# A change to a kernel

A Trainium2 kernel in raw Bass for eight cores. Each change is traced through the code before it is run; then its result is given, and at the end why.

## The inputs

From the reference program:

~~~python
kernel_name = 'mk_sandwich_d1_jaxref_2048_ee11a4'
def setup_inputs(seed: int = 0):
    np.random.seed(seed)
    _w = jnp.asarray
    def _L0_attn_setup():
        import jax, jax.numpy as jnp
        import numpy as np
        B, T, C = (4, 4096, 2048)
        def _scan_op(a, bb):
            g_i, v_i = a
            g_j, v_j = bb
            return (g_j * g_i, g_j * v_i + v_j)
        key = jax.random.key(seed)
        k1, k2 = jax.random.split(key)
        x = jax.random.normal(k1, (B, T, C), dtype=jnp.float32)
        W = jax.random.normal(k2, (2 * C, C), dtype=jnp.float32) * (1.0 / np.sqrt(C))
        b = jnp.zeros((2 * C,), dtype=jnp.float32)
        return {'x': x, 'W': W, 'b': b}
    _L0_attn_in = _L0_attn_setup()
    def _L0_ffn_setup():
        import jax, jax.numpy as jnp
        import numpy as np
        B, S, D, H = (8, 4096, 2048, 5120)
        def ternarize_weight(w):
            abs_mean = jnp.maximum(jnp.mean(jnp.abs(w)), 1e-05)
            thr = 0.7 * abs_mean
            one = jnp.ones((), dtype=w.dtype)
            q = jnp.where(w > thr, one, jnp.where(w < -thr, -one, jnp.zeros((), dtype=w.dtype)))
            return w + jax.lax.stop_gradient(q * abs_mean - w)
        key = jax.random.key(seed)
        k1, k2, k3 = jax.random.split(key, 3)
        x = jax.random.normal(k1, (B, S, D), dtype=jnp.float32)
        w_fc = jax.random.normal(k2, (H, D), dtype=jnp.float32) / np.sqrt(D).astype(np.float32)
        w_proj = jax.random.normal(k3, (D, H), dtype=jnp.float32) / np.sqrt(H).astype(np.float32)
        return {'x': x, 'w_fc': w_fc, 'w_proj': w_proj}
    _L0_ffn_in = _L0_ffn_setup()
    _d = {
        "L0_attn_x": _L0_attn_in["x"],
        "L0_attn_W": _L0_attn_in["W"],
        "L0_attn_b": _L0_attn_in["b"],
        "L0_ffn_w_fc": _L0_ffn_in["w_fc"],
        "L0_ffn_w_proj": _L0_ffn_in["w_proj"],
    }
    _x0 = _d["L0_attn_x"]
    _d["L0_attn_x"] = jax.random.normal(jax.random.fold_in(jax.random.key(seed), 1), (16, 2048, 2048), dtype=_x0.dtype)
    del _x0
    return _d
~~~

## The kernel

This version passes the check below. Parts that the changes do not touch are left out, as marked.

~~~python
import collections
import contextlib
import numpy as np
import concourse.bass as bass
import concourse.mybir as mybir
from concourse.bass_utils import run_bass_kernel_spmd
F32 = mybir.dt.float32
BF16 = mybir.dt.bfloat16
FP8 = mybir.dt.float8e4
AF = mybir.ActivationFunctionType
ALU = mybir.AluOpType
AX = mybir.AxisListType
T, C, D, H = 4096, 2048, 4096, 5120
SEQ = 2048
EPS = 1e-5
P = 128
KC = C // P
NP = C // P
CHA = 256
NA = T // CHA
TA = CHA // P
CHF = 512
NF = T // CHF
TF = CHF // P
HT = H // P
NCB = C // 512
HG = 2
NW = 5
NST = 4
NPC = 5
HH = HT // 2
NS = 14
NZ = 7
QDT = FP8
NX = 4
NHT = 21
AHEAD = 9
K2, T2 = KC // 2, CHF // 2
NPR = T // P // 2
NW_IN = NP * 4
BELOW = 1.0 - 2.0 ** -24
class Passed:
    def __init__(self, e):
        self.e, self.at = e, {}
    def wait_ge(self, sem, value):
        if self.at.get(sem.name, 0) < value:
            self.at[sem.name] = value
            self.e.wait_ge(sem, value)
class Work:
    def __init__(self):
        self.order, self.nth, self.count = [], {}, collections.Counter()
    def do(self, what, *at):
        self.count[what] += 1
        self.nth[(what, *at)] = self.count[what]
        self.order.append((what, *at))
    def mark(self, what, *at):
        self.count[what] += 1
        self.nth[(what, *at)] = self.count[what]
    def __call__(self, what, *at):
        return self.nth[(what, *at)]
    def has(self, what, *at):
        return (what, *at) in self.nth
PRODUCTS = (
# ... lines 64 to 69 left out
    (6, (((2, 2), "add", 1),)),
)
SEVEN = (
    (5, ((1, 2), (1, 1)), (), ()),
    (2, ((2, 1), (2, 2)), (), ()),
    (3, (), (((1, 2), "add"), ((2, 2), "rsub")), ((1, 2),)),
    (1, (), (((1, 1), "rsub"), ((2, 2), "add")), ()),
    (7, (), (((1, 1), "add"),), ()),
    (4, (), (((1, 1), "add"), ((2, 1), "add")), ((1, 1), (2, 1))),
    (6, (), (((2, 2), "sub"),), ((2, 2),)),
)
ROW_SUMS = {5: (11, 12, ALU.add), 7: (12, 22, ALU.subtract), 2: (21, 22, ALU.add), 6: (21, 11, ALU.subtract),
            1: (11, 22, ALU.add)}
def hidden_at(k, j):
    n = k * NP + j
    return NHT + n if n < NX else (n - NX) % NHT
def plan():
    w = Work()
    do, mark = w.do, w.mark
    ring, size = [0], [4]
    last = {}
    w.bank, w.bank_before = {}, {}
    def take_bank(*u):
        n = ring[0] % size[0]
        ring[0] += 1
        w.bank[u], w.bank_before[u] = n, last.get(n)
        last[n] = u
# ... lines 97 to 109 left out
    def w_load():
        for n in range(NW_IN):
            if n + NW - 1 < NW_IN and n:
                do("w_in", n + NW - 1)
            do("w_cast", n)
            if n % 2:
                yield
    phase, half = [""], [False]
    slabs = [0]
    def slab_ahead(n, of):
        while slabs[0] < of + min(n + 3, 2 * HT):
            do("slab_in", slabs[0])
            slabs[0] += 1
    def abs_pass(s):
        phase[0] = "abs"
        for n in range(2 * HT):
            slab_ahead(n, s * 320 // 2)
            do("abs", s, n)
            yield
    def mean_abs(s):
        do("mean_sum", s)
        yield
        yield
        yield
        take_bank("mean_mm", s)
        do("mean_mm", s)
        yield
        do("mean_thr", s)
# ... lines 138 to 140 left out
        phase[0] = "tern"
# ... lines 142 to 156 left out
        phase[0] = "tern"
# ... lines 158 to 173 left out
    def gemm1(k, j):
        take_bank("gemm1", k, j)
        do("gemm1", k, j)
    def trans(k, tt, pairs):
        for j in pairs:
            do("trans", k, tt, j)
    def back_do(k, parts):
        for p in parts.split():
            what = {"x": "res_in", "s": "stats2", "t": "join", "q": "stats3", "n": "norm3"}[p[0]]
            do(what, k, int(p[1]))
            if what == "join":
                for b in range(4, 8):
                    last[b] = ("join", k, int(p[1]))
    BACK = {3: "s0", 4: "t0", 5: "q0", 7: "s1 n0", 8: "x1", 11: "t1", 12: "q1", 14: "n1"}
    def back_slot(k, j):
        if j < 3:
            trans(k, 0, [12 + j])
        back_do(k, BACK.get(j, ""))
    def back_late(k, j):
        if j == 2:
            trans(k, 0, [15])
        if j == 5:
            trans(k, 1, range(NP))
# ... lines 197 to 199 left out
    def take_z(*u):
        i = nz[0] % NZ
        nz[0] += 1
        w.z[u], w.z_before[u] = i, z_last.get(i)
        z_last[i] = u
    def take_hst(*u):
        i = nhst[0] % NST
        nhst[0] += 1
        w.hst[u] = i
        mark("hst%d" % i, *u)
        return i
    def fc(q, ht):
        take_bank("fc", q, ht)
        take_z("fc", q, ht)
        if ht % HG == 0:
            take_hst("fc", q, ht)
        mark("fin", "fc", q, ht)
        do("fc", q, ht)
        if ht % HG:
            do("h_store", "fc", q, ht - 1)
    def seven(q, g):
        take_hst("seven", q, g, 1)
        take_hst("seven", q, g, 2)
        done = {1: 0, 2: 0}
        for m, puts, adds, ends in SEVEN:
            take_bank("seven", q, g, m)
            for rc in puts:
                take_z("seven", q, g, rc)
                mark("put", q, g, rc)
            for rc, _ in adds:
                mark("add", q, g, rc, m)
            for rc in ends:
                mark("fin", "seven", q, g, rc)
            do("seven", q, g, m)
            for r, _ in ends:
                done[r] += 1
                if done[r] == 2:
                    do("h_store", "seven", q, g, r)
            yield
    def chunk_stored(q):
        w.stored[q] = {i: w.count["hst%d" % i] for i in range(NST)}
    w.slot, w.slot_after, slot_free = {}, {}, []
    w.sums, nsum = {}, [0]
    w.y_before, y_last = {}, {}
    def a_in(p, r, c):
        i, after = slot_free.pop(0)
        w.slot[p, r, c], w.slot_after[p, r, c] = i, after
        mark("slot%d" % i, p, r, c)
        do("a_in", p, r, c)
    def a_sum(p, m):
        w.sums[p, m] = nsum[0]
        nsum[0] += 1
        do("a_sum", p, m)
    def prod(p, m):
        for c in range(2):
            take_bank("prod", p, m, c)
            mark("prod_mm", p, m, c)
            for (r, h), how, end in dict(PRODUCTS)[m]:
                u = ("y_set" if how == "set" else "y_add", p, r, h, c, m)
                mark(*u)
                w.y_before[u] = y_last.get((r, h, c))
                y_last[r, h, c] = u
                if end:
                    mark("y_stat", p, r, h, c)
        do("prod", p, m)
# ... lines 265 to 294 left out
    def step(g, n=1):
        for _ in range(n):
            if next(g, "end") == "end":
                return
    def drain(g):
        for _ in g:
            pass
# ... lines 302 to 306 left out
    WL = w_load()
# ... lines 308 to 316 left out
    ROWS = rows()
# ... lines 318 to 343 left out
    PREP = prep_fc()
    for k in range(2, NA):
        end = k == NA - 1
# ... lines 347 to 378 left out
    def prep_two(rate):
        owed[0] += rate
        while owed[0] >= 1.0:
            owed[0] -= 1.0
            step(PREP2)
        if half[0]:
            step(PREP2)
    for ht in range(HT):
        if ht < NP:
            back_slot(NA - 1, ht)
        if ht in (15, 21, 27, 33):
# ... lines 390 to 399 left out
    chunk_stored(0)
    size[0], ring[0] = 8, 0
    plain = list(range(NS, HH)) + list(range(HH + NS, HT))
    FIRST = 2
    for q in range(1, NF):
        end = q == NF - 1
        if end:
            drain(PREP2)
        do("t_make", q)
        if q == 1:
            for g in range(HT - 30, NS):
                do("wx_place", g)
        for ht in plain[:FIRST]:
            fc(q, ht)
        for g in range(0, NS, 2):
            for n, _ in enumerate(seven(q, g)):
                if not end and n < 6:
                    prep_two(0.34 if phase[0] == "abs" else 0.28)
        if end:
            slot_free += [(i, [("seven", q, NS - 2, 6)]) for i in range(3)]
            a_in(0, 1, 1)
            do("w7_in", 3)
            a_in(0, 2, 2)
            a_in(0, 1, 2)
            for m in (1, 5, 7):
                do("w7_in", m)
        for n, ht in enumerate(plain[FIRST:]):
            if not end:
                if n == 0:
                    for tt in range(TF):
                        do("x3_in", q + 1, tt)
                if n < 8:
                    prep_two(1.6 if phase[0] == "abs" else 0.97)
            elif n == 6:
                do("w7_in", 4)
            fc(q, ht)
        chunk_stored(q)
# ... lines 437 to 444 left out
def build_program():
    nc = bass.Bass("TRN2", target_bir_lowering=False)
    x_d = nc.dram_tensor("x", [T // P, P, C], F32, kind="ExternalInput").ap()
    w_d = nc.dram_tensor("W", [NP, 2, 2, P, 8 * P], F32, kind="ExternalInput").ap()
    bT_d = nc.dram_tensor("bT", [P, D // P], F32, kind="ExternalInput").ap()
    wfc_d = nc.dram_tensor("wfc", [HT, 2, P, 8 * P], F32, kind="ExternalInput").ap()
    wpj_d = nc.dram_tensor("wpj", [2, HH, 2, P, 2 * 512], F32, kind="ExternalInput").ap()
    id32_d = nc.dram_tensor("id32", [P, P], F32, kind="ExternalInput").ap()
    out_d = nc.dram_tensor("out", [T // P, P, C], F32, kind="ExternalOutput").ap()
    x1_d = nc.dram_tensor("x1_s", [T // P, P, C], F32).ap()
    qfc_d = nc.dram_tensor("qfc_s", [HT, P, KC * P], QDT).ap()
    xh_d = nc.dram_tensor("xh_s", [T // P, P, C], BF16).ap()
    w7_d = nc.dram_tensor("w7_s", [7, P, 2, HH, 512], QDT).ap()
    h_d = nc.dram_tensor("h_s", [T // P, P, HT * P], BF16).ap()
    est = contextlib.ExitStack()
    sem = lambda n: est.enter_context(nc.semaphore(n))
    sems = lambda n, k: [sem(f"{n}{i}") for i in range(k)]
    with est:
        def sb(stack, n, s, d):
            return stack.enter_context(nc.sbuf_tensor(n, s, d))
# ... lines 465 to 467 left out
        def columns(name, names, w):
            t = sb(est, name, [P, w * len(names)], F32)
            return {n: t[:, w * i:w * i + w] for i, n in enumerate(names)}
# ... lines 471 to 498 left out
        cf = contextlib.ExitStack()
        wx1 = sb(cf, "wx1", [P, 4, 3, 1024], QDT)
        sb(cf, "gap2", [P, 12 * 1024], FP8)
        hst_b = [sb(cf, f"hst_b{i}", [P, TF, HG, P], BF16) for i in range(NST)]
        wx2 = sb(cf, "wx2", [P, 1, 3, 1024], QDT)
        cf.close()
        sb(est, "below", [P, 39 * 1024], FP8)
        psA = [est.enter_context(nc.psum_tensor(f"psA{i}", [P, 512], F32)) for i in range(4)]
        psB = est.enter_context(nc.psum_tensor("psB", [P, 2048], F32))
        banks = [t[:, :] for t in psA] + [psB[:, i * 512:(i + 1) * 512] for i in range(4)]
# ... lines 509 to 518 left out
        rf = contextlib.ExitStack()
        xn1T0 = sb(rf, "xn1T0", [P, KC, CHF], BF16)
        zb = [sb(rf, f"zb{i}", [P, CHF], F32) for i in range(NZ)]
        wq = sb(rf, "wq", [P, HT, KC * P], QDT)
        xn1T1 = sb(rf, "xn1T1", [P, KC, CHF], BF16)
        q4 = [sb(rf, f"q4_{i}", [P, 4, 512], QDT) for i in range(2)]
        q5 = [sb(rf, f"q5_{i}", [P, 5, 512], QDT) for i in range(2)]
        tx = sb(rf, "tx", [P, KC // 2, CHF // 2], BF16)
        wx0 = sb(rf, "wx0", [P, 9, 3, 1024], QDT)
        rf.close()
        xn1T = [xn1T0, xn1T1]
        wx = [t[:, g] for t, n in ((wx0, 9), (wx1, 4), (wx2, 1)) for g in range(n)]
        rh = contextlib.ExitStack()
        sb(rh, "gap3", [P, 126 * 1024], FP8)
        hst_a = [sb(rh, f"hst_a{i}", [P, TF, HG, P], BF16) for i in range(NST)]
# ... lines 534 to 551 left out
        d_const, d_xin, d_xs, d_xh = sem("d_const"), sem("d_xin"), sem("d_xs"), sem("d_xh")
        d_w, d_slab, d_turn, d_turn1 = sems("d_w", NW), sems("d_slab", 3), sems("d_turn", 2), sem("d_turn_row1")
        d_xr, d_x1, d_q, d_wq = sems("d_xr", 2), sems("d_x1", 2), sems("d_q", 3), sems("d_wq", 10)
        d_x3, d_hs, d_q7, d_w7 = sems("d_x3", 2), sems("d_hs", NST), sems("d_q7", 2), sems("d_w7", 7)
        d_pc, d_xb, d_out = sems("d_pc", NPC), sems("d_xb", 2), sems("d_out", 2)
        s_gemm1, s_trans, s_mean_mm, s_fc, s_seven, s_prod = map(sem, (
            "s_gemm1", "s_trans", "s_mean_mm", "s_fc", "s_seven", "s_prod"))
# ... lines 559 to 565 left out
        s_fin, s_put, s_add, s_wx_make, s_wx_place, s_xsum = map(sem, (
            "s_fin", "s_put", "s_add", "s_wx_make", "s_wx_place", "s_xsum"))
        s_a_sum, s_y_set, s_y_add, s_y_stat, s_stats4, s_rs4, s_shift4, s_out = map(sem, (
            "s_a_sum", "s_y_set", "s_y_add", "s_y_stat", "s_stats4", "s_rs4", "s_shift4", "s_out"))
        w = plan()
        LAST_SEVEN = ("seven", NF - 1, NS - 2, 6)
        DONE_W = 2 * NP
        def cast_sem(n):
            return (s_wgate, s_wvalue)[n // 2 % 2], n // 4 * 2 + n % 2 + 1
        def xin_nth(n):
            return n if n else 1
        def turn_nth(n):
            return sum((m // 2 - n // 2) % 2 == 0 for m in range(n + 1) if m != 1)
        def xr_nth(k, tt):
            return TA * k + tt if k else 1
        def rows_buf(k, tt):
            return (xr2, 1) if (k, tt) == (0, 1) else (xr, 0)
        def slab_of(m):
            return (NW_IN + m) % 3
        def x3_landed(q):
            return 16 * TF * (q // 2 + 1)
        def operand(q, m):
            x, o = xn1T[q % 2], xn1T[(q + 1) % 2]
            quarter = lambda t, r, c: t[:, (r - 1) * K2:r * K2, (c - 1) * T2:c * T2]
            return {3: quarter(o, 1, 1), 1: quarter(o, 1, 2), 7: quarter(o, 2, 1), 4: quarter(o, 2, 2),
                    6: tx[:, :, :], 5: quarter(x, 2, 2), 2: quarter(x, 1, 1)}[m]
        X_SUMS = ((3, (1, 2), (2, 2), ALU.subtract), (1, (1, 1), (2, 2), ALU.add), (7, (2, 1), (2, 2), ALU.add),
                  (4, (2, 1), (1, 1), ALU.subtract), (6, (1, 1), (1, 2), ALU.add))
        XSUM_NTH = {m: n + 1 for n, (m, _, _, _) in enumerate(X_SUMS)}
        def wq_of(g, r, c):
            return wq[:, g + HH * (r - 1), (c - 1) * K2 * P:c * K2 * P]
        def fc_weight(g, m, ct):
            c = slice(ct * P, (ct + 1) * P)
            if m in (1, 5, 2):
                return wx[g][:, {1: 0, 5: 1, 2: 2}[m], c]
            return wq_of(g, *{3: (1, 1), 4: (2, 2), 7: (1, 2), 6: (2, 1)}[m])[:, c]
        def hidden(k, j, a, b):
            i = hidden_at(k, j)
            return hTr[:, i, a:b] if i < NHT else hTx[:, i - NHT, a:b]
        def hst_of(q, i):
            return (hst_b if q else hst_a)[i]
        def y_at(r, h, c):
            return y[r - 1][:, ((h - 1) * 2 + c) * 512:((h - 1) * 2 + c + 1) * 512]
        def rows_of(p, rc):
            return pc[w.slot[p, rc // 10, rc % 10]]
        def rows_landed(p, rc):
            i = w.slot[p, rc // 10, rc % 10]
            return d_pc[i], 16 * w("slot%d" % i, p, rc // 10, rc % 10)
        def pj_half(n):
            return q4[(n // 2) % 2][:, 2 * (n % 2):2 * (n % 2) + 2, :].rearrange("p a n -> p (a n)")
        with nc.Block() as block:
            @block.sync
            def _(e):
                p = Passed(e)
                for what, *at in w.order:
# ... lines 621 to 684 left out
                    elif what == "x3_in":
                        q, tt = at
                        n = q * TF + tt
                        p.wait_ge(d_xh, 16 * w("norm3", n // TA, n % TA))
                        if q < 2:
                            p.wait_ge(s_gemm1, w("gemm1", NA - 1, (1, NP - 1)[q]))
                        else:
                            p.wait_ge(s_seven, w("seven", q - 1, NS - 2, 6))
                        e.dma_start(out=xn1T[q % 2][:, :, tt * P:(tt + 1) * P], in_=xh_d[n],
                                    transpose=True).then_inc(d_x3[q % 2], 16)
                    elif what == "w7_in":
                        m, = at
                        p.wait_ge(s_seven, w(*LAST_SEVEN))
                        if m in (4, 2, 6):
                            p.wait_ge(s_fc, w("fc", NF - 1, HH - 1 if m == 4 else HT - 1))
                        if m == 6:
                            p.wait_ge(s_fin, 2 * w.count["fin"])
                        p.wait_ge(d_q7[0], 16 * HT)
                        p.wait_ge(d_q7[1], 16 * HT)
# ... lines 704 to 739 left out
            def _(e):
                p = Passed(e)
                def bank_empty(*u):
                    if w.bank_before[u] is None:
                        return
                    what, *at = w.bank_before[u]
                    if what == "gemm1":
                        p.wait_ge(s_gates, 2 * w("scan", *at))
                    elif what == "mean_mm":
                        p.wait_ge(s_mean_thr, 3 * at[0] + 1)
                    elif what == "join":
                        p.wait_ge(s_join, 2 * w("join", *at))
                    elif what == "fc":
                        p.wait_ge(s_fin, 2 * w("fin", "fc", *at) - 1)
                    elif what == "seven":
                        q, g, m = at
                        puts, adds = next((a, b) for n, a, b, _ in SEVEN if n == m)
                        if adds:
                            p.wait_ge(s_add, w("add", q, g, adds[-1][0], m))
                        else:
                            p.wait_ge(s_put, w("put", q, g, puts[-1]))
                    elif what == "prod":
                        a, m, c = at
                        (r, h), how, _ = dict(PRODUCTS)[m][-1]
                        if how == "set":
                            p.wait_ge(s_y_set, w("y_set", a, r, h, c, m))
                        else:
                            p.wait_ge(s_y_add, w("y_add", a, r, h, c, m))
                for what, *at in w.order:
# ... lines 769 to 796 left out
                    elif what == "fc":
# ... lines 798 to 800 left out
                        p.wait_ge(d_wq[ht // 4], 16)
                        p.wait_ge(d_x3[q % 2], x3_landed(q))
                        for ct in range(KC):
                            mm = e.matmul(bank, wq[:, ht, ct * P:(ct + 1) * P], xn1T[q % 2][:, ct, :],
                                          start=(ct == 0), stop=(ct == KC - 1))
                        mm.then_inc(s_fc, 1)
                    elif what == "seven":
                        q, g, m = at
                        bank = banks[w.bank["seven", q, g, m]]
                        bank_empty("seven", q, g, m)
                        if m in XSUM_NTH:
                            p.wait_ge(s_xsum, 5 * (q - 1) + XSUM_NTH[m])
                        p.wait_ge(s_wx_place, 2 * w("wx_place", g + 1))
                        for s in range(2):
                            for ct in range(K2):
                                mm = e.matmul(bank[:, s * T2:(s + 1) * T2], fc_weight(g + s, m, ct),
                                              operand(q, m)[:, ct, :], start=(ct == 0), stop=(ct == K2 - 1))
                        mm.then_inc(s_seven, 1)
                    elif what == "prod":
                        a, m = at
# ... lines 821 to 835 left out
            def _(e):
                p = Passed(e)
                def row_stats(s_done, first, src, st, mv, ve, scaled):
                    for j in range(4):
                        e.bn_stats(st[:, 6 * j:6 * j + 6], src[:, 512 * j:512 * j + 512]).then_inc(s_done, 1)
                    p.wait_ge(s_done, first + 4)
                    p.wait_ge(*scaled)
                    e.bn_aggr(mv, st[:, :]).then_inc(s_done, 1)
                    p.wait_ge(s_done, first + 5)
                    e.tensor_scalar(out=ve, in0=mv[:, 1:2], scalar1=EPS, scalar2=None, op0=ALU.add).then_inc(s_done, 1)
                    e.tensor_scalar(out=mv[:, 0:1], in0=mv[:, 0:1], scalar1=-1.0, scalar2=None,
                                    op0=ALU.mult).then_inc(s_done, 1)
                for what, *at in w.order:
# ... lines 849 to 939 left out
                    elif what == "pj_sum":
# ... lines 941 to 952 left out
                        e.tensor_tensor(out=q5[k][:, 4, :], in0=q4[k][:, 0, :], in1=q4[k][:, 3, :],
                                        op=ALU.add, saturate=False).then_inc(s_pj_sum, 1)
                    elif what == "wx_make":
                        g, = at
                        p.wait_ge(d_wq[g // 4], 16)
                        p.wait_ge(d_wq[(g + HH) // 4], 16)
                        p.wait_ge(s_trans, w.count["trans"])
                        p.wait_ge(s_gemm1, w.count["gemm1"])
                        p.wait_ge(s_scan, w.count["scan"])
                        p.wait_ge(s_norm1, w.count["norm1"])
                        for i in range(3):
                            p.wait_ge(d_q[i], 16 * ((80 - i + 2) // 3))
                        for n, (a, b) in enumerate((((1, 1), (2, 2)), ((1, 1), (1, 2)), ((2, 1), (2, 2)))):
                            e.tensor_tensor(out=wx[g][:, n, :], in0=wq_of(g, *a), in1=wq_of(g, *b), op=ALU.add,
                                            saturate=False).then_inc(s_wx_make, 1)
                    elif what == "wx_place":
                        g, = at
                        p.wait_ge(s_wx_make, 3 * w("wx_make", g))
                        p.wait_ge(s_fc, w("fc", 0, g + HH))
                        e.tensor_tensor(out=wq_of(g, 1, 2), in0=wq_of(g, 1, 2), in1=wq_of(g, 2, 2), op=ALU.subtract,
                                        saturate=False).then_inc(s_wx_place, 1)
                        e.tensor_tensor(out=wq_of(g, 2, 1), in0=wq_of(g, 1, 1), in1=wq_of(g, 2, 1), op=ALU.subtract,
                                        saturate=False).then_inc(s_wx_place, 1)
                    elif what == "t_make":
                        q, = at
                        p.wait_ge(s_fc, w("fc", q - 1, HT - 1))
                        if q > 1:
                            p.wait_ge(s_seven, w("seven", q - 1, NS - 2, 6))
                        p.wait_ge(d_x3[q % 2], x3_landed(q))
                        quarter = lambda r, c: xn1T[q % 2][:, (r - 1) * K2:r * K2, (c - 1) * T2:c * T2]
                        for m, a, b, o in X_SUMS:
                            e.tensor_tensor(out=operand(q, m), in0=quarter(*a), in1=quarter(*b), op=o).then_inc(s_xsum, 1)
                    elif what == "seven":
                        q, g, m = at
                        bank = banks[w.bank["seven", q, g, m]]
                        for rc, how in next(a for n, _, a, _ in SEVEN if n == m):
                            z = zb[w.z["seven", q, g, rc]][:, :]
                            p.wait_ge(s_seven, w("seven", q, g, m))
                            p.wait_ge(s_put, w("put", q, g, rc))
                            earlier = [n for n, _, a, _ in SEVEN if rc in dict(a)]
                            if earlier[0] != m:
                                p.wait_ge(s_add, w("add", q, g, rc, earlier[earlier.index(m) - 1]))
                            a, b, o = {"add": (z, bank, ALU.add), "sub": (z, bank, ALU.subtract),
                                       "rsub": (bank, z, ALU.subtract)}[how]
                            e.tensor_tensor(out=z, in0=a, in1=b, op=o).then_inc(s_add, 1)
                    elif what == "a_sum":
                        a, m = at
                        one, two, o = ROW_SUMS[m]
# ... lines 1001 to 1003 left out
                        if n == 0:
                            p.wait_ge(s_fin, 2 * w.count["fin"])
                        elif n == 1:
                            for i in range(NST):
# ... lines 1008 to 1071 left out
            def _(e):
                p = Passed(e)
                def square(nth, z, q, user, out, src):
                    i = w.hst[user]
                    p.wait_ge(s_fin, 2 * nth - 1)
                    if w("hst%d" % i, *user) > 1:
                        p.wait_ge(d_hs[i], 16 * (w("hst%d" % i, *user) - 1))
                    if q:
                        p.wait_ge(d_x1[0], 16 * xr_nth(NA - 1, TA - 1))
                        p.wait_ge(s_norm3, w.count["norm3"])
                    e.activation(out=out, in_=src, func=AF.Square).then_inc(s_fin, 1)
                def z_empty(*u):
                    if w.z_before[u] is not None:
                        what, *at = w.z_before[u]
                        p.wait_ge(s_fin, 2 * w("fin", what, *at))
                for what, *at in w.order:
# ... lines 1088 to 1162 left out
                    elif what == "fc":
# ... lines 1164 to 1166 left out
                        user = ("fc", q, ht - ht % HG)
                        p.wait_ge(s_fc, w("fc", q, ht))
                        z_empty("fc", q, ht)
                        e.activation(out=z[:, :], in_=banks[w.bank["fc", q, ht]], func=AF.Relu,
                                     scale=amc["am_fc"][:, :]).then_inc(s_fin, 1)
                        square(nth, z, q, user, hst_of(q, w.hst[user])[:, :, ht % HG, :],
                               z[:, :].rearrange("p (a b) -> p a b", a=TF))
                    elif what == "seven":
                        q, g, m = at
                        puts, ends = next((a, b) for n, a, _, b in SEVEN if n == m)
                        for rc in puts:
                            p.wait_ge(s_seven, w("seven", q, g, m))
                            z_empty("seven", q, g, rc)
                            e.copy(out=zb[w.z["seven", q, g, rc]][:, :],
                                   in_=banks[w.bank["seven", q, g, m]]).then_inc(s_put, 1)
                        for r, c in ends:
                            z = zb[w.z["seven", q, g, (r, c)]]
                            nth = w("fin", "seven", q, g, (r, c))
                            user = ("seven", q, g, r)
                            p.wait_ge(s_add, w("add", q, g, (r, c), m))
                            e.activation(out=z[:, :], in_=z[:, :], func=AF.Relu,
                                         scale=amc["am_fc"][:, :]).then_inc(s_fin, 1)
                            square(nth, z, q, user, hst_of(q, w.hst[user])[:, 2 * c - 2:2 * c, :, :].rearrange(
                                "p a s b -> p s a b"), z[:, :].rearrange("p (s a b) -> p s a b", s=2, a=2))
# ... lines 1191 to 1211 left out
            def _(e):
                p = Passed(e)
                for what, *at in w.order:
# ... lines 1215 to 1257 left out
                    elif what == "norm3":
                        k, tt = at
                        p.wait_ge(s_norm3, w("norm3", k, tt))
                        e.dma_start(out=xh_d[k * TA + tt], in_=xn3[:, :]).then_inc(d_xh, 16)
                    elif what == "h_store":
                        user = tuple(at)
                        q, i = user[1], w.hst[user]
                        if user[0] == "fc":
                            ht = user[2]
                            p.wait_ge(s_fin, 2 * w("fin", "fc", q, ht + 1))
                        else:
                            g, r = user[2:]
                            ht = g + HH * (r - 1)
                            p.wait_ge(s_fin, 2 * w("fin", "seven", q, g, (r, 1 if r == 1 else 2)))
                        e.dma_start(out=h_d[q * TF:(q + 1) * TF, :, ht * P:(ht + HG) * P].rearrange("a p c -> p a c"),
                                    in_=hst_of(q, i)[:, :, :, :].rearrange("p a s b -> p a (s b)")
                                    ).then_inc(d_hs[i], 16)
# ... lines 1275 to 1303 left out
        in_maps.append(dict(x=xs, W=Wl, bT=bT, wfc=wfcl, wpj=wpjl, id32=id32))
# ... lines 1305 to 1308 left out
~~~

## The check

Each version is built for the chip and then run in the instruction-level simulator with its race detector on. The run must end, and the outputs must be finite and agree with the reference within bounds. A version can fail by a data race, a semaphore race, a deadlock, NaN or inf, wrong values, a read of memory that it has not written, or a refusal by the build. The simulator fills memory that was never written with NaN and refuses most reads of bytes that still belong to an earlier tile.

## Change 1, to the kernel above

~~~diff
--- before.py
+++ after.py
@@ -29,7 +29,7 @@
 NST = 4
 NPC = 5
 HH = HT // 2
-NS = 14
+NS = 16
 NZ = 7
 QDT = FP8
 NX = 4
@@ -70,14 +70,15 @@
     (6, (((2, 2), "add", 1),)),
 )
 SEVEN = (
-    (5, ((1, 2), (1, 1)), (), ()),
-    (2, ((2, 1), (2, 2)), (), ()),
-    (3, (), (((1, 2), "add"), ((2, 2), "rsub")), ((1, 2),)),
-    (1, (), (((1, 1), "rsub"), ((2, 2), "add")), ()),
-    (7, (), (((1, 1), "add"),), ()),
-    (4, (), (((1, 1), "add"), ((2, 1), "add")), ((1, 1), (2, 1))),
-    (6, (), (((2, 2), "sub"),), ((2, 2),)),
+    (1, "A", (1, 1), None, None),
+    (2, "C", None, (1, 1), (1, 1)),
+    (6, "A", (1, 2), None, None),
+    (5, "B", (2, 2), None, None),
+    (7, "A", None, (2, 2), (2, 2)),
+    (3, "B", None, (1, 2), (1, 2)),
+    (4, "A", None, None, (2, 1)),
 )
+LAST_OF = {"C": 2, "B": 3, "A": 4}
 ROW_SUMS = {5: (11, 12, ALU.add), 7: (12, 22, ALU.subtract), 2: (21, 22, ALU.add), 6: (21, 11, ALU.subtract),
             1: (11, 22, ALU.add)}
 def hidden_at(k, j):
@@ -217,25 +218,26 @@
         do("fc", q, ht)
         if ht % HG:
             do("h_store", "fc", q, ht - 1)
-    def seven(q, g):
-        take_hst("seven", q, g, 1)
-        take_hst("seven", q, g, 2)
-        done = {1: 0, 2: 0}
-        for m, puts, adds, ends in SEVEN:
-            take_bank("seven", q, g, m)
-            for rc in puts:
-                take_z("seven", q, g, rc)
-                mark("put", q, g, rc)
-            for rc, _ in adds:
-                mark("add", q, g, rc, m)
-            for rc in ends:
-                mark("fin", "seven", q, g, rc)
-            do("seven", q, g, m)
-            for r, _ in ends:
-                done[r] += 1
-                if done[r] == 2:
-                    do("h_store", "seven", q, g, r)
-            yield
+    def seven(q, *groups):
+        for m, chain, put, add, end in SEVEN:
+            for g in groups:
+                if m in (1, 2, 5):
+                    take_bank("seven", q, g, chain)
+                if put:
+                    take_z("seven", q, g, put)
+                    mark("put", q, g, put)
+                if add:
+                    mark("add", q, g, add)
+                if m in (2, 7):
+                    take_hst("seven", q, g, end[0])
+                if end:
+                    if not add:
+                        take_z("seven", q, g, end)
+                    mark("fin", "seven", q, g, end)
+                do("seven", q, g, m)
+                if m in (3, 4):
+                    do("h_store", "seven", q, g, end[0])
+                yield m
     def chunk_stored(q):
         w.stored[q] = {i: w.count["hst%d" % i] for i in range(NST)}
     w.slot, w.slot_after, slot_free = {}, {}, []
@@ -400,7 +402,6 @@
     chunk_stored(0)
     size[0], ring[0] = 8, 0
     plain = list(range(NS, HH)) + list(range(HH + NS, HT))
-    FIRST = 2
     for q in range(1, NF):
         end = q == NF - 1
         if end:
@@ -409,28 +410,26 @@
         if q == 1:
             for g in range(HT - 30, NS):
                 do("wx_place", g)
-        for ht in plain[:FIRST]:
-            fc(q, ht)
-        for g in range(0, NS, 2):
-            for n, _ in enumerate(seven(q, g)):
-                if not end and n < 6:
-                    prep_two(0.34 if phase[0] == "abs" else 0.28)
+        for g in range(0, NS, 4):
+            for m in seven(q, g, g + 2):
+                if not end and m != 4:
+                    prep_two(0.3 if phase[0] == "abs" else 0.25)
         if end:
-            slot_free += [(i, [("seven", q, NS - 2, 6)]) for i in range(3)]
+            slot_free += [(i, [("seven", q, NS - 2, 4)]) for i in range(3)]
             a_in(0, 1, 1)
             do("w7_in", 3)
             a_in(0, 2, 2)
             a_in(0, 1, 2)
             for m in (1, 5, 7):
                 do("w7_in", m)
-        for n, ht in enumerate(plain[FIRST:]):
+        for n, ht in enumerate(plain):
             if not end:
                 if n == 0:
                     for tt in range(TF):
                         do("x3_in", q + 1, tt)
                 if n < 8:
                     prep_two(1.6 if phase[0] == "abs" else 0.97)
-            elif n == 6:
+            elif n == 4:
                 do("w7_in", 4)
             fc(q, ht)
         chunk_stored(q)
@@ -500,7 +499,7 @@
         wx1 = sb(cf, "wx1", [P, 4, 3, 1024], QDT)
         sb(cf, "gap2", [P, 12 * 1024], FP8)
         hst_b = [sb(cf, f"hst_b{i}", [P, TF, HG, P], BF16) for i in range(NST)]
-        wx2 = sb(cf, "wx2", [P, 1, 3, 1024], QDT)
+        wx2 = sb(cf, "wx2", [P, 2, 3, 1024], QDT)
         cf.close()
         sb(est, "below", [P, 39 * 1024], FP8)
         psA = [est.enter_context(nc.psum_tensor(f"psA{i}", [P, 512], F32)) for i in range(4)]
@@ -523,11 +522,10 @@
         xn1T1 = sb(rf, "xn1T1", [P, KC, CHF], BF16)
         q4 = [sb(rf, f"q4_{i}", [P, 4, 512], QDT) for i in range(2)]
         q5 = [sb(rf, f"q5_{i}", [P, 5, 512], QDT) for i in range(2)]
-        tx = sb(rf, "tx", [P, KC // 2, CHF // 2], BF16)
-        wx0 = sb(rf, "wx0", [P, 9, 3, 1024], QDT)
+        wx0 = sb(rf, "wx0", [P, 10, 3, 1024], QDT)
         rf.close()
         xn1T = [xn1T0, xn1T1]
-        wx = [t[:, g] for t, n in ((wx0, 9), (wx1, 4), (wx2, 1)) for g in range(n)]
+        wx = [t[:, g] for t, n in ((wx0, 10), (wx1, 4), (wx2, 2)) for g in range(n)]
         rh = contextlib.ExitStack()
         sb(rh, "gap3", [P, 126 * 1024], FP8)
         hst_a = [sb(rh, f"hst_a{i}", [P, TF, HG, P], BF16) for i in range(NST)]
@@ -568,7 +566,7 @@
         s_a_sum, s_y_set, s_y_add, s_y_stat, s_stats4, s_rs4, s_shift4, s_out = map(sem, (
             "s_a_sum", "s_y_set", "s_y_add", "s_y_stat", "s_stats4", "s_rs4", "s_shift4", "s_out"))
         w = plan()
-        LAST_SEVEN = ("seven", NF - 1, NS - 2, 6)
+        LAST_SEVEN = ("seven", NF - 1, NS - 2, 4)
         DONE_W = 2 * NP
         def cast_sem(n):
             return (s_wgate, s_wvalue)[n // 2 % 2], n // 4 * 2 + n % 2 + 1
@@ -587,18 +585,16 @@
         def operand(q, m):
             x, o = xn1T[q % 2], xn1T[(q + 1) % 2]
             quarter = lambda t, r, c: t[:, (r - 1) * K2:r * K2, (c - 1) * T2:c * T2]
-            return {3: quarter(o, 1, 1), 1: quarter(o, 1, 2), 7: quarter(o, 2, 1), 4: quarter(o, 2, 2),
-                    6: tx[:, :, :], 5: quarter(x, 2, 2), 2: quarter(x, 1, 1)}[m]
-        X_SUMS = ((3, (1, 2), (2, 2), ALU.subtract), (1, (1, 1), (2, 2), ALU.add), (7, (2, 1), (2, 2), ALU.add),
-                  (4, (2, 1), (1, 1), ALU.subtract), (6, (1, 1), (1, 2), ALU.add))
-        XSUM_NTH = {m: n + 1 for n, (m, _, _, _) in enumerate(X_SUMS)}
+            return {1: quarter(x, 1, 1), 2: quarter(x, 2, 1), 3: quarter(x, 2, 2), 5: quarter(o, 1, 1),
+                    6: quarter(o, 1, 2), 7: quarter(o, 2, 1), 4: quarter(o, 2, 2)}[m]
+        XSUM_NTH = {5: 1, 6: 2, 7: 3, 4: 4}
         def wq_of(g, r, c):
             return wq[:, g + HH * (r - 1), (c - 1) * K2 * P:c * K2 * P]
         def fc_weight(g, m, ct):
             c = slice(ct * P, (ct + 1) * P)
-            if m in (1, 5, 2):
-                return wx[g][:, {1: 0, 5: 1, 2: 2}[m], c]
-            return wq_of(g, *{3: (1, 1), 4: (2, 2), 7: (1, 2), 6: (2, 1)}[m])[:, c]
+            if m in (5, 6, 3):
+                return wx[g][:, {5: 0, 6: 1, 3: 2}[m], c]
+            return wq_of(g, *{1: (1, 1), 2: (1, 2), 4: (2, 2), 7: (2, 1)}[m])[:, c]
         def hidden(k, j, a, b):
             i = hidden_at(k, j)
             return hTr[:, i, a:b] if i < NHT else hTx[:, i - NHT, a:b]
@@ -689,7 +685,7 @@
                         if q < 2:
                             p.wait_ge(s_gemm1, w("gemm1", NA - 1, (1, NP - 1)[q]))
                         else:
-                            p.wait_ge(s_seven, w("seven", q - 1, NS - 2, 6))
+                            p.wait_ge(s_seven, w("seven", q - 1, NS - 2, 4))
                         e.dma_start(out=xn1T[q % 2][:, :, tt * P:(tt + 1) * P], in_=xh_d[n],
                                     transpose=True).then_inc(d_x3[q % 2], 16)
                     elif what == "w7_in":
@@ -752,12 +748,11 @@
                     elif what == "fc":
                         p.wait_ge(s_fin, 2 * w("fin", "fc", *at) - 1)
                     elif what == "seven":
-                        q, g, m = at
-                        puts, adds = next((a, b) for n, a, b, _ in SEVEN if n == m)
-                        if adds:
-                            p.wait_ge(s_add, w("add", q, g, adds[-1][0], m))
+                        q, g, chain = at
+                        if chain == "A":
+                            p.wait_ge(s_fin, 2 * w("fin", "seven", q, g, (2, 1)) - 1)
                         else:
-                            p.wait_ge(s_put, w("put", q, g, puts[-1]))
+                            p.wait_ge(s_add, w("add", q, g, {"B": (1, 2), "C": (1, 1)}[chain]))
                     elif what == "prod":
                         a, m, c = at
                         (r, h), how, _ = dict(PRODUCTS)[m][-1]
@@ -806,15 +801,29 @@
                         mm.then_inc(s_fc, 1)
                     elif what == "seven":
                         q, g, m = at
-                        bank = banks[w.bank["seven", q, g, m]]
-                        bank_empty("seven", q, g, m)
+                        chain = next(c for n, c, *_ in SEVEN if n == m)
+                        bank = banks[w.bank["seven", q, g, chain]]
+                        if m in (1, 2, 5):
+                            bank_empty("seven", q, g, chain)
+                        elif m == 6:
+                            p.wait_ge(s_put, w("put", q, g, (1, 1)))
+                        elif m == 7:
+                            p.wait_ge(s_put, w("put", q, g, (1, 2)))
+                        elif m == 3:
+                            p.wait_ge(s_put, w("put", q, g, (2, 2)))
+                        else:
+                            p.wait_ge(s_add, w("add", q, g, (2, 2)))
                         if m in XSUM_NTH:
-                            p.wait_ge(s_xsum, 5 * (q - 1) + XSUM_NTH[m])
-                        p.wait_ge(s_wx_place, 2 * w("wx_place", g + 1))
+                            p.wait_ge(s_xsum, 4 * (q - 1) + XSUM_NTH[m])
+                        if m in (5, 6, 3):
+                            p.wait_ge(s_wx_make, 3 * w("wx_make", g + 1))
+                        elif m == 7:
+                            p.wait_ge(s_wx_place, w("wx_place", g + 1))
                         for s in range(2):
                             for ct in range(K2):
                                 mm = e.matmul(bank[:, s * T2:(s + 1) * T2], fc_weight(g + s, m, ct),
-                                              operand(q, m)[:, ct, :], start=(ct == 0), stop=(ct == K2 - 1))
+                                              operand(q, m)[:, ct, :], start=(m in (1, 2, 5) and s == 0 and ct == 0),
+                                              stop=(ct == K2 - 1), skip_group_check=True)
                         mm.then_inc(s_seven, 1)
                     elif what == "prod":
                         a, m = at
@@ -962,39 +971,51 @@
                         p.wait_ge(s_norm1, w.count["norm1"])
                         for i in range(3):
                             p.wait_ge(d_q[i], 16 * ((80 - i + 2) // 3))
-                        for n, (a, b) in enumerate((((1, 1), (2, 2)), ((1, 1), (1, 2)), ((2, 1), (2, 2)))):
-                            e.tensor_tensor(out=wx[g][:, n, :], in0=wq_of(g, *a), in1=wq_of(g, *b), op=ALU.add,
-                                            saturate=False).then_inc(s_wx_make, 1)
+                        if g == NS - 1:
+                            p.wait_ge(d_xh, 16 * w.count["norm3"])
+                        first = 3 * (w("wx_make", g) - 1)
+                        s1_, s2_, s4_ = (wx[g][:, n, :] for n in range(3))
+                        e.tensor_tensor(out=s1_, in0=wq_of(g, 2, 1), in1=wq_of(g, 2, 2), op=ALU.add,
+                                        saturate=False).then_inc(s_wx_make, 1)
+                        p.wait_ge(s_wx_make, first + 1)
+                        e.tensor_tensor(out=s2_, in0=s1_, in1=wq_of(g, 1, 1), op=ALU.subtract,
+                                        saturate=False).then_inc(s_wx_make, 1)
+                        p.wait_ge(s_wx_make, first + 2)
+                        e.tensor_tensor(out=s4_, in0=wq_of(g, 1, 2), in1=s2_, op=ALU.subtract,
+                                        saturate=False).then_inc(s_wx_make, 1)
                     elif what == "wx_place":
                         g, = at
                         p.wait_ge(s_wx_make, 3 * w("wx_make", g))
                         p.wait_ge(s_fc, w("fc", 0, g + HH))
-                        e.tensor_tensor(out=wq_of(g, 1, 2), in0=wq_of(g, 1, 2), in1=wq_of(g, 2, 2), op=ALU.subtract,
-                                        saturate=False).then_inc(s_wx_place, 1)
                         e.tensor_tensor(out=wq_of(g, 2, 1), in0=wq_of(g, 1, 1), in1=wq_of(g, 2, 1), op=ALU.subtract,
                                         saturate=False).then_inc(s_wx_place, 1)
                     elif what == "t_make":
                         q, = at
                         p.wait_ge(s_fc, w("fc", q - 1, HT - 1))
                         if q > 1:
-                            p.wait_ge(s_seven, w("seven", q - 1, NS - 2, 6))
+                            p.wait_ge(s_seven, w("seven", q - 1, NS - 2, 4))
                         p.wait_ge(d_x3[q % 2], x3_landed(q))
+                        first = 4 * (q - 1)
                         quarter = lambda r, c: xn1T[q % 2][:, (r - 1) * K2:r * K2, (c - 1) * T2:c * T2]
-                        for m, a, b, o in X_SUMS:
-                            e.tensor_tensor(out=operand(q, m), in0=quarter(*a), in1=quarter(*b), op=o).then_inc(s_xsum, 1)
+                        e.tensor_tensor(out=operand(q, 5), in0=quarter(1, 2), in1=quarter(1, 1),
+                                        op=ALU.subtract).then_inc(s_xsum, 1)
+                        p.wait_ge(s_xsum, first + 1)
+                        e.tensor_tensor(out=operand(q, 6), in0=quarter(2, 2), in1=operand(q, 5),
+                                        op=ALU.subtract).then_inc(s_xsum, 1)
+                        e.tensor_tensor(out=operand(q, 7), in0=quarter(2, 2), in1=quarter(1, 2),
+                                        op=ALU.subtract).then_inc(s_xsum, 1)
+                        p.wait_ge(s_xsum, first + 2)
+                        e.tensor_tensor(out=operand(q, 4), in0=quarter(2, 1), in1=operand(q, 6),
+                                        op=ALU.subtract).then_inc(s_xsum, 1)
                     elif what == "seven":
                         q, g, m = at
-                        bank = banks[w.bank["seven", q, g, m]]
-                        for rc, how in next(a for n, _, a, _ in SEVEN if n == m):
-                            z = zb[w.z["seven", q, g, rc]][:, :]
+                        chain, _, add, _ = next(v for n, *v in SEVEN if n == m)
+                        if add:
+                            z = zb[w.z["seven", q, g, add]][:, :]
                             p.wait_ge(s_seven, w("seven", q, g, m))
-                            p.wait_ge(s_put, w("put", q, g, rc))
-                            earlier = [n for n, _, a, _ in SEVEN if rc in dict(a)]
-                            if earlier[0] != m:
-                                p.wait_ge(s_add, w("add", q, g, rc, earlier[earlier.index(m) - 1]))
-                            a, b, o = {"add": (z, bank, ALU.add), "sub": (z, bank, ALU.subtract),
-                                       "rsub": (bank, z, ALU.subtract)}[how]
-                            e.tensor_tensor(out=z, in0=a, in1=b, op=o).then_inc(s_add, 1)
+                            p.wait_ge(s_put, w("put", q, g, add))
+                            e.tensor_tensor(out=z, in0=z, in1=banks[w.bank["seven", q, g, chain]],
+                                            op=ALU.add).then_inc(s_add, 1)
                     elif what == "a_sum":
                         a, m = at
                         one, two, o = ROW_SUMS[m]
@@ -1173,18 +1194,23 @@
                                z[:, :].rearrange("p (a b) -> p a b", a=TF))
                     elif what == "seven":
                         q, g, m = at
-                        puts, ends = next((a, b) for n, a, _, b in SEVEN if n == m)
-                        for rc in puts:
+                        chain, put, add, end = next(v for n, *v in SEVEN if n == m)
+                        bank = banks[w.bank["seven", q, g, chain]]
+                        if put:
                             p.wait_ge(s_seven, w("seven", q, g, m))
-                            z_empty("seven", q, g, rc)
-                            e.copy(out=zb[w.z["seven", q, g, rc]][:, :],
-                                   in_=banks[w.bank["seven", q, g, m]]).then_inc(s_put, 1)
-                        for r, c in ends:
-                            z = zb[w.z["seven", q, g, (r, c)]]
-                            nth = w("fin", "seven", q, g, (r, c))
+                            z_empty("seven", q, g, put)
+                            e.copy(out=zb[w.z["seven", q, g, put]][:, :], in_=bank).then_inc(s_put, 1)
+                        if end:
+                            r, c = end
+                            z = zb[w.z["seven", q, g, end]]
+                            nth = w("fin", "seven", q, g, end)
                             user = ("seven", q, g, r)
-                            p.wait_ge(s_add, w("add", q, g, (r, c), m))
-                            e.activation(out=z[:, :], in_=z[:, :], func=AF.Relu,
+                            if add:
+                                p.wait_ge(s_add, w("add", q, g, end))
+                            else:
+                                p.wait_ge(s_seven, w("seven", q, g, m))
+                                z_empty("seven", q, g, end)
+                            e.activation(out=z[:, :], in_=z[:, :] if add else bank, func=AF.Relu,
                                          scale=amc["am_fc"][:, :]).then_inc(s_fin, 1)
                             square(nth, z, q, user, hst_of(q, w.hst[user])[:, 2 * c - 2:2 * c, :, :].rearrange(
                                 "p a s b -> p s a b"), z[:, :].rearrange("p (s a b) -> p s a b", s=2, a=2))
@@ -1268,7 +1294,7 @@
                         else:
                             g, r = user[2:]
                             ht = g + HH * (r - 1)
-                            p.wait_ge(s_fin, 2 * w("fin", "seven", q, g, (r, 1 if r == 1 else 2)))
+                            p.wait_ge(s_fin, 2 * w("fin", "seven", q, g, (r, 2 if r == 1 else 1)))
                         e.dma_start(out=h_d[q * TF:(q + 1) * TF, :, ht * P:(ht + HG) * P].rearrange("a p c -> p a c"),
                                     in_=hst_of(q, i)[:, :, :, :].rearrange("p a s b -> p a (s b)")
                                     ).then_inc(d_hs[i], 16)
~~~

### Trace

1. Hunks in order.
 - `NS` 14→16.
 - `SEVEN` becomes (m, chain, put, add, end), with chains A, B, C as PSUM banks; `LAST_OF` is added.
 - `seven(q, *groups)` interleaves groups and takes banks only at m 1, 2, 5. `take_z`, `take_hst` and the marks move.
 - `FIRST = 2` and the two leading `fc(q, ht)` are removed. The loop is `range(0, NS, 4)`, and all of `plain` now follows the sevens. `w7_in(4)` goes from n 6 to n 4.
 - `wx2` gets 2 groups, `tx` goes, `wx0` gets 10 groups.
 - `LAST_SEVEN`, `x3_in` and `t_make` waits name m 4.
 - `operand`, `fc_weight` and `XSUM_NTH` take a new product scheme.
 - TensorE: new `bank_empty`, new waits per m, `start` only for (m 1, 2, 5; s 0; ct 0).
 - VectorE: chained `wx_make`, a single `wx_place`, four `t_make` sums, one add per m.
 - ScalarE: put/end with an optional direct read of the bank.
 - `h_store` waits on (1,2) or (2,1).

2. Algebra. Weights: S1 = W21+W22 (wx 0), S2 = S1−W11 (wx 1), S4 = W12−S2 (wx 2), S3 = W11−W21 placed in (2,1). Inputs: T1 = x12−x11, T2 = x22−T1, T3 = x22−x12, and m 4 holds x21−T2. Chain A runs P1, P1+P6, +P7, +W22(x21−T2), which ends as output (2,1). z(1,1) = P1+P2. z(2,2) = P5 + chain A after m 7. z(1,2) = chain A after m 6 + (P5+P3). These are the seven products of Winograd's form with consistent signs, so the values are right on paper.

3. PSUM bits. `start=(m in (1, 2, 5) and s == 0 and ct == 0)` clears the bank once. Columns 256–511 then find clear bits and overwrite, while later m's add. That is the per-element rule the Trainium skill's PSUM page gives for `has_written`. Mid-group reads are synchronised: m 6 waits put (1,1), m 7 put (1,2), m 3 put (2,2), m 4 `s_add` of (2,2). Each names the last reader of the bank about to be written, so nothing is left open here.

4. Banks with ring 8, first pair g 0, 2: A 0, 1; C 2, 3; B 4, 5. Second pair: A 6, 7; C 0, 1; B 2, 3. C of g 4 on bank 0 has A of g 0 before it and waits `s_fin` 2n−1 of (2,1), whose Relu is the last read. One `mean_mm` taken in between makes seven takes, still short of reuse of a live A.

5. z slots, ring 7, eight takes a pair. z0 (1,1)g0, z1 (1,1)g2, z2 and z3 (1,2), z4 and z5 (2,2), z6 (2,1)g0, then z0 (2,1)g2. The last waits the fin of (1,1)g0, which was issued at m 2. The next pair's z1, z2 follow the fins of (1,1)g2 and (1,2)g0. No cycle appears.

6. hst slots, ring 4: r 1 is taken at m 2 for both groups and r 2 at m 7 for both. Stores come at m 3 and m 4, and their waits are (1,2) and (2,1), the later half of each row. The next pair's `square` waits `d_hs` of stores already earlier in the order. Closed by `p.wait_ge(d_hs[i], 16 * (w("hst%d" % i, *user) - 1))`.

7. Space. The rf stack: 16+14+80+16+4+5 = 135 KiB, then `wx0` 30 KiB ends at 165, against 166 before. The cf stack: 12+12+8+6 = 38 KiB, inside `below` of 39 KiB. The bytes 135–139 KiB now belong to `wx0`; what lies there earlier is in left-out lines, so nothing is concluded. The new wait on `d_xh` guards g 15.

8. Weight waits. `wx_place` increments once a group and m 7 waits `w("wx_place", g + 1)`; the counts agree. Products 5, 6, 3 wait `3 * w("wx_make", g + 1)`. The call sites of `wx_make` are left out. The chained sums in `wx_make` and `t_make` wait on the preceding increments (`first + 1`, `first + 2`), so same-engine read-after-write is covered.

9. Inputs to the products. Which wait orders TensorE after the transposing DMA that fills `xn1T[q % 2]`? Products 5, 6, 7, 4 wait `s_xsum`; VectorE waited `p.wait_ge(d_x3[q % 2], x3_landed(q))` in `t_make`, so those follow the DMA. Products 1, 2, 3 read quarters of `x` itself. Product 3 follows 6 and 5 in the queue, thus behind `s_xsum`. Products 1 and 2 come first.

10. Trip q = 1, first TensorE item: `seven` (1, 0, 1). Its lines: `bank_empty("seven", q, g, chain)`; m 1 is not in `XSUM_NTH`, not in (5, 6, 3), not 7. Then matmuls read `quarter(x, 1, 1)` of `xn1T[1]`. The same holds for (1, 2, 1), and m 2 reads `quarter(x, 2, 1)` with no other wait than its bank.
 Before the change the two `fc(q, ht)` of `plain[:FIRST]` stood ahead and carried `p.wait_ge(d_x3[q % 2], x3_landed(q))` on TensorE. Their removal takes that wait along. The next `fc` of this q comes after all sevens.

11. Could another path order it? Banks 0 and 1 were last used in q 0; for an `fc` user the wait is `s_fin`. ScalarE's printed `fc` and `square` wait `s_fc`, `s_fin`, `d_hs`, `d_x1`, `s_norm3`, none of which follows `d_x3[1]`. TensorE's own `fc(0, ...)` waits `d_x3[0]`, the other buffer's semaphore. `d_hs` follows GpSimd stores that wait only `s_fin`. So the DMA write of `xn1T[1]` and the first matmul reads have no ordering among the printed lines.

12. Same at q = 2 and at q = 7: `x3_in` is issued in the previous q once `s_seven` reaches its last value, and m 1 again waits only on a bank released by `fin` of a plain `fc`. Late in q the data has very likely landed, so the numbers may be right, but no edge says so.

13. Remaining places. `plain` is 16–19 and 36–39, so `w7_in(4)` at n 4 follows `fc(NF-1, 19)`. `x3_in(q+1)` overwrites the T sums only after seven m 4 of g 14, the last in TensorE order. Both hold.

14. Weighing. Nothing found stops the build or makes a cycle, and the arithmetic holds. The lost `d_x3` wait ahead of products 1 and 2 is present on every schedule as an unordered DMA write and TensorE read, first at q 1. The forecast is that the race detector reports it there. The remaining doubt is an ordering through left-out lines.

Verdict before the run: it fails with a data race (chance of passing: 12 in 100).

### Result

The version failed with a data race.

~~~text
RaceCondition: Single-core race (core 0)
READ(xn1T0) without proper synchronization with prior op WRITE(xn1T0) that updates d_x30 to 80, but this READ only waited on d_x30 >= 64. The prior op is SDMA packets on HWDGE queue of SP (qSPDynamicHW) engines 0,1,2,3,4,5,6,7,8,9,10,11,12,13,14,15 (#440 on engine 0).
Prior Instruction I-853 :  SP DmaTransposeAnt out=[dt.bfloat16@xn1T0_set:[[8192, 128], [512, 16], [1, 128]]] in=[dt.bfloat16@xh_s_set+2097152:[[2048, 128], [1, 2048]]] tile_src_rows=16 tile_src_cols=128  update:S[d_x30]+=16
Current Instruction I-12622 :  PE Matmult out=[dt.float32@psA0_set:[[512, 128], [1, 256]]] in=[dt.bfloat16@xn1T0_set:[[8192, 128], [1, 256]], dt.float8e4@wq_set:[[81920, 128], [1, 128]]] start_tensor_calc=True stop_tensor_calc=False tile_size=(128, 128) tile_position=(0, 0) 
~~~

## Trying a fix

Steps 9, 10 and 12 already found this fault. The message shows its q = 2 case: matmul I-12622 reads `xn1T0` having waited for `d_x30` only up to 64, the four transposes of q = 0, while I-853 raises it to 80; `x3_landed(2)` is 128.

~~~diff
--- before.py
+++ after.py
@@ -803,4 +803,5 @@
                         q, g, m = at
                         chain = next(c for n, c, *_ in SEVEN if n == m)
+                        p.wait_ge(d_x3[q % 2], x3_landed(q))
                         bank = banks[w.bank["seven", q, g, chain]]
                         if m in (1, 2, 5):
~~~

The wait stands before every product, and `Passed` emits it once for each q, ahead of product 1. All four transposes of that q stand earlier in the order and wait on nothing later, so no cycle arises; the next increments of that semaphore follow the last product of a later q. Space and counts stay. The doubt is a second fault behind left-out lines, likely in the bytes that `wx0` and `wx2` newly cover, which weighs moderately. Chance of passing: 79 in 100.

The patched version passed the check.

The pass confirms that the added `d_x3` wait closes the reported race and brings no deadlock; the patched version was not run on a chip. It cures the fault and keeps the change whole. It gives up letting product 1 start before all four transposes have landed, although its quarter spans only two. The forecast's doubt about `wx0` and `wx2` guessed at left-out lines, and the check found nothing there.

## Why change 1 failed

The rule is the Trainium skill's DMA page: a transfer's data has landed only once its full completion count has arrived. Before the change, the two `fc` items of `plain[:FIRST]` carried TensorE's wait for that count ahead of every product of the trip.

A chip has no other ordering in the printed lines and could multiply stale sums. The eight plain `fc` in between probably leave time for the data; not run.

The trace in hindsight. The forecast of a data race was right. Steps 9, 10 and 12 decided it, and they hold.

Step 14 is false in "reports it there", since its "first at q 1" is not shown: the report is for q = 2, the trip that step 12 had named.

Step 11's missing order at q = 1 is not shown by the message. It rested on printed lines only, with left-out lines as the doubt stated in step 14. Step 7 left the bytes at 135–139 KiB open and step 8 the `wx_make` call sites; the patched version, which keeps both, passed the simulator.

To carry over. When a reordering moves or removes the first instruction of an iteration on an engine, list the waits it alone carried and check that each later reader on that engine of the same DMA-filled buffer is still ordered after a wait for the full completion count.
